# A change to a kernel

A Trainium2 kernel in raw Bass. Each change is traced through the code before it is run; then its result is given, and at the end why.

## The kernel

This version passes the check below. Parts that the changes do not touch are left out, as marked.

~~~python
import numpy as np
import concourse.bass as bass
from concourse import mybir
F32 = mybir.dt.float32
BF = mybir.dt.bfloat16
U32 = mybir.dt.uint32
ALU = mybir.AluOpType
ACT = mybir.ActivationFunctionType
AX = mybir.AxisListType.X
NB, NT, T = 4, 4, 512
NEG = -1e30
class Rec:
# ... lines 13 to 17 left out
        self.ap, self.free, self.banks = ap, [], banks
# ... lines 19 to 41 left out
        before = self.dmas[n - NDS] if n >= NDS else None
# ... lines 43 to 113 left out
    fr = (t[:, None] * inv[None]).astype(f)
# ... lines 115 to 121 left out
    c["rqa"], c["rqb"], c["rka"], c["rkb"] = tile(ca * s2), tile(sa * s2), tile(ca / s2), tile(sa / s2)
# ... lines 123 to 125 left out
    cl, sl, cu, su, tk = (np.zeros((128, 512)) for _ in range(5))
# ... lines 127 to 151 left out
        for _ in range(3):
# ... lines 153 to 165 left out
def _lay(v):
    f = np.float32
    o, cb, al, ar = _tables()
# ... lines 169 to 181 left out
        w1 = g("w1")
        o["w1" + s] = np.concatenate([pad(w1[:, h:h + 341].T, 384) for h in (0, 341)]).T
        b1 = g("b1")
# ... lines 185 to 189 left out
    wq, wk = v["L1_attn_Wq"], v["L1_attn_Wk"]
    q3, k3 = wq.reshape(128, 16, 8), wk.reshape(128, 16, 8)
# ... lines 192 to 195 left out
    u, vv = v["L1_attn_u"], v["L1_attn_v"]
# ... lines 197 to 229 left out
    for r in REG:
        src = cb if r == "cb" else o
# ... lines 232 to 237 left out
class Ring:
    def __init__(self, aps):
        self.s, self.n = [Slot(a) for a in aps], 0
    def next(self):
        self.n += 1
        return self.s[(self.n - 1) % len(self.s)]
def program(nc, A, out, stages):
# ... lines 245 to 249 left out
    tot = {r: offsets(r)[1] for r in REG}
    RA = enter(nc.sbuf_tensor("RA", [128, max(tot["ra"], tot["rb"] + 1536)], F32))
    RC = enter(nc.sbuf_tensor("RC", [128, max(tot["rc"], tot["rd"])], F32))
    CC = enter(nc.sbuf_tensor("CC", [128, tot["cc"]], F32))
    CB = enter(nc.sbuf_tensor("CB", [128, tot["cb"]], BF))
    XT = enter(nc.sbuf_tensor("XT", [128, NB, 516], F32))
    XK = enter(nc.sbuf_tensor("XK", [128, NB, T], F32))
    YB = enter(nc.sbuf_tensor("YB", [128, 2, T], F32))
    ST = enter(nc.sbuf_tensor("ST", [128, 2, 64], F32))
    ARN = 28100
    AR = enter(nc.sbuf_tensor("AR", [128, ARN], F32))
    PS = enter(nc.psum_tensor("PS", [128, 8, 512], F32))
# ... lines 262 to 266 left out
    W = {}
# ... lines 268 to 270 left out
    bank = [Slot(PS[:, i, :]) for i in range(8)]
    ident = W["id"]
    at = [0]
    def carve(*shape):
        n = int(np.prod(shape[1:]))
        a = AR[0:shape[0], at[0]:at[0] + n]
        at[0] += n
        assert at[0] <= ARN, at[0]
        if len(shape) == 3:
            a = a.rearrange("p (a b) -> p a b", a=shape[1])
        if len(shape) == 4:
            a = a.rearrange("p (a b c) -> p a b c", a=shape[1], b=shape[2])
        return a
    def t(fn, *d):
        return Q.add("t", lambda: fn(nc.tensor), *d)
    def v(fn, *d):
        return Q.add("v", lambda: fn(nc.vector), *d)
    def s(fn, *d):
        return Q.add("s", lambda: fn(nc.scalar), *d)
    def g(fn, *d):
        return Q.add("g", lambda: fn(nc.gpsimd), *d)
    def mm(o, l, r, start, stop, *d):
        return t(lambda e: e.matmul(o, l, r, start=start, stop=stop), *d)
    def tr(o, i, *d):
        return t(lambda e: e.transpose(o, i, ident), *d)
    def load(dst, src, *d):
        return Q.dma("y", lambda: nc.sync.dma_start(dst, src), *d)
    ld = {}
    ld["x"] = load(XK[:, :, :], A["x"].rearrange("p (b c) -> p b c", b=NB))
    ld["cc"] = load(CC[:, :], A["cc"])
    ld["cb"] = load(CB[:, :], A["cb"])
    n0 = sum(w for _, w in L_S0)
    n1 = sum(w for _, w in L_S1) + n0
    ra = tot["ra"]
# ... lines 305 to 311 stand in the diff
        bk = bank[b]
        for q in range(NT):
            r = tr(bk.ap[:, 128 * q:128 * q + 128], XK[:, b, 128 * q:128 * q + 128], ld["x"], ld["cc"])
        xt_ready[b] = v(lambda e, b=b, bk=bk: e.tensor_copy(XT[:, b, 0:512], bk.ap[:, :]), r)
        bk.free = [xt_ready[b]]
    Q.barrier()
    yring = Ring([YB[:, i, :] for i in range(2)])
    sring = Ring([ST[:, i, :] for i in range(2)])
    def norm_rows(y, st, dst, *d):
        for q in range(NT):
            r = v(lambda e, q=q: e.bn_stats(st[:, 6 * q:6 * q + 6], y[:, 128 * q:128 * q + 128]), d)
        for q in range(NT):
            r2 = v(lambda e, q=q: e.bn_aggr(st[:, 24 + 2 * q:26 + 2 * q], st[:, 6 * q:6 * q + 6]), r)
        ve = v(lambda e: e.tensor_scalar_add(st[:, 32:36], st[:, 25:32:2], 1e-5), r2)
        sd = s(lambda e: e.activation(st[:, 36:40], st[:, 32:36], ACT.Sqrt), ve)
        rs = v(lambda e: e.reciprocal(st[:, 40:44], st[:, 36:40]), sd)
        out = []
        for q in range(NT):
            out.append(v(lambda e, q=q: e.tensor_scalar(dst[:, 128 * q:128 * q + 128], y[:, 128 * q:128 * q + 128],
# ... lines 331 to 345 stand in the diff
        L1 = kind == 1
        KTb = [carve(128, 2, 512) if L1 else carve(128, 1, 512) for _ in range(2)]
        QTb = [carve(128, 4, 512) if L1 else carve(128, 1, 512) for _ in range(2 - L1)]
        vp = carve(128, 4 * 16, 32)
        Vp = vp.rearrange("p (k h) c -> p k h c", k=4)
        if L1:
            QKV = carve(128, 4, 128)
            TMP = QKV.rearrange("p a b -> p (a b)")
        qm = Ring([carve(128, 2 if L1 else 1, 512) for _ in range(2)])
        NBLK = 5 if L1 else 4
        PP = Ring([carve(128, NBLK * 128) for _ in range(3)])
        PT = Ring([carve(128, 4, NBLK * 128) for _ in range(5)])
        OG = [carve(128, 512) for _ in range(4)]
        on = carve(128, 512)
        OT = carve(128, 512)
        nm = Ring([carve(128, 2) for _ in range(6)])
        DEN = [carve(128, 4, 16) for _ in range(2)]
        RD = carve(128, 4, 16)
        if L1:
            SUP = [carve(128, 4, 16) for _ in range(2)]
            NMX = [carve(128, 4, 16) for _ in range(2)]
            VS = [carve(128, 4, 128) for _ in range(2)]
            LASTROW = carve(128, 16)
        if kind == 2:
# ... lines 370 to 374 left out
            lal = [load(alt, A["al"]), load(art, A["ar"])]
# ... lines 376 to 384 left out
        st = {"kt": [[], []], "qt": [[], []], "vp": [vz], "on": [], "OT": [], "rd": [], "den": [[], []], "nmx": [],
              "qkv": [], "vs": [[], []]}
        prep = {}
        def project(b):
            x = XT[:, b, 0:512]
            kt, qt = KTb[b % 2], QTb[0 if L1 else b % 2]
# ... lines 391 to 394 left out
            if not L1:
                wq = W["Wa"][:, 0:128] if kind == 0 else W["Wq2"]
                wk = W["Wa"][:, 128:256] if kind == 0 else W["Wk2"]
                wv = W["Wa"][:, 256:384] if kind == 0 else W["Wv2"]
                bq, bk_, bv = (W["baq"], W["bak"], W["bav"]) if kind == 0 else (W["bq2"], W["bk2"], W["bv2"])
# ... lines 400 to 405 left out
            else:
                for gi in range(2):
# ... lines 408 to 411 left out
                    for up in range(2):
                        xs = XT[:, b, up:512 + up]
# ... lines 414 to 416 left out
                        r1 = v(lambda e, gi=gi, cw=cw, o=o: e.scalar_tensor_tensor(
# ... lines 418 to 593 left out
        def post(b):
# ... lines 595 to 610 left out
            for q in range(NT):
                def piece(q=q):
# ... lines 613 to 617 left out
                    src = bk.ap.rearrange("p (h c) -> p h c", h=16)[:, :, 0:8]
# ... lines 619 to 636 left out
            def proj():
# ... lines 638 to 646 left out
                a = g(lambda e: e.tensor_tensor(y.ap.rearrange("p (q c) -> p q c", q=4),
                                                XK[:, b, :].rearrange("p (q c) -> p q c", q=4),
                                                W[wn[4]].unsqueeze(1).broadcast_to((128, 4, 128)), ALU.add),
                      y.free, xk_ready[b], lw)
                a = v(lambda e: e.tensor_tensor(y.ap, y.ap, bk.ap, ALU.add), a, r)
                bk.free = [a]
                box["a"], box["yr"] = a, y
            out.append(proj)
            def fin():
                d = finish(b, box["yr"].ap, bk, box["a"])
                box["yr"].free = [d]
            out.append(fin)
# ... lines 659 to 665 left out
        for n in range(len(units) + 2):
            new = n < len(units) and n % 64 == 0
            while turned <= (n - 1 if new else n - 2):
                back(turned)
                turned += 1
            if new:
                project(n // 64)
            if n < len(units):
                scores(n)
                expo(n)
        while later:
            later.pop(0)()
        Q.barrier()
    def stage1():
# ... lines 680 to 917 stand in the diff
        for i in range(k):
            o = dst if i == 0 else scr
            r = v(lambda e, i=i, o=o: e.tensor_scalar(o, W["io"][:, 0:n], idx[:, i:i + 1], wts[:, i:i + 1],
                                                      ALU.is_equal, ALU.mult), d, r)
            if i:
                r = v(lambda e: e.tensor_tensor(dst, dst, scr, ALU.add), r)
        return r
    def stage3():
        at[0] = 0
        GS = carve(128, 4, 8)
        MX = carve(128, 4, 8)
# ... lines 929 to 931 left out
        PW = carve(128, 4, 2)
        EE = carve(128, 4, 2)
        WE = [carve(128, 4, 8) for _ in range(2)]
        SL = Ring([carve(128, 512) for _ in range(3)])
        GG = Ring([carve(128, 2, 512) for _ in range(2)])
        lw = [ld[3], ld["cc"]]
# ... lines 938 to 940 left out
        for b in range(NB):
            x = XT[:, b, 0:512]
            we = WE[b % 2]
            bk = bank[7]
            for q in range(NT):
                r = mm(bk.ap[:, 8 * q:8 * q + 8], XT[:, b, 128 * q:128 * q + 128], W["Wg"], True, True, bk.free, lw,
                       xt_ready[b])
# ... lines 948 to 954 left out
            d1 = v(lambda e: e.tensor_tensor(EE[:, :, 0:1], MX[:, :, 1:2], MX[:, :, 0:1], ALU.subtract), m)
            e1 = s(lambda e: e.activation(EE[:, :, 1:2], EE[:, :, 0:1], ACT.Exp), d1)
            e2 = v(lambda e: e.tensor_scalar(EE[:, :, 0:1], EE[:, :, 1:2], 1.0, None, ALU.add), e1)
            e3 = v(lambda e: e.reciprocal(PW[:, :, 0:1], EE[:, :, 0:1]), e2)
# ... lines 959 to 964 left out
            prev = None
            for ex in range(8):
                gg = GG.next()
                for hc in range(2):
                    c0 = ex * 256 + hc * 128
                    ba, bb = bank[2 * (nb % 2)], bank[2 * (nb % 2) + 1]
                    nb += 1
                    r1 = mm(ba.ap, W["E1"][:, c0:c0 + 128], x, True, True, ba.free, lw, xt_ready[b])
                    r2 = mm(bb.ap, W["E2"][:, c0:c0 + 128], x, True, True, bb.free)
                    sl = SL.next()
# ... lines 975 to 979 left out
                by = bank[4 + ex % 3]
                for q in range(NT):
                    for hc in range(2):
                        c0 = (ex * 2 + hc) * 128
# ... lines 984 to 986 left out
                for q in range(NT):
                    src = XK[:, b, :] if ex == 0 else acc
                    qs = slice(128 * q, 128 * q + 128)
                    prev_q = v(lambda e, by=by, q=q, qs=qs, src=src, we=we, acc=acc, ex=ex: e.scalar_tensor_tensor(
# ... lines 991 to 997 left out
    def stage5():
        at[0] = 0
        H = [Ring([carve(128, 4, 512) for _ in range(2)]) for _ in range(3)]
        SL = Ring([carve(128, 512) for _ in range(3)])
# ... lines 1002 to 1047 left out
    def stage6():
# ... lines 1049 to 1055 left out
        OT = carve(128, 8, 512)
# ... lines 1057 to 1061 left out
        CP.free = [ld[7], ld[3]]
# ... lines 1063 to 1079 left out
        def values(b):
            for k in range(4):
                for hf in range(2):
                    bk = bank[6 + hf]
                    r = mm(bk.ap, XT[:, b, 128 * k:128 * k + 128], W["Wv3"][:, 512 * hf:512 * hf + 512], True, True,
                           bk.free, lw, xt_ready[b])
                    c = s(lambda e, k=k, hf=hf, bk=bk: e.activation(V[:, k, 512 * hf:512 * hf + 512], bk.ap, ACT.Copy),
                          r, vfree)
                    bk.free = [c]
            vrec[b] = c
# ... lines 1090 to 1093 left out
            def one():
                qz = QZ.next()
                bk = bank[6]
                r = mm(bk.ap, W["Wq3"][:, cs], x, True, True, bk.free, lw, xt_ready[b])
                q0 = v(lambda e: e.tensor_scalar(qz.ap[0:64, 0, :], bk.ap[0:64, :], 0.125, None, ALU.mult), r, qz.free, zr)
                q1 = v(lambda e: e.tensor_scalar(qz.ap[64:128, 1, :], bk.ap[64:128, :], 0.125, None, ALU.mult), r, zr)
                bk.free = [q1]
                P_["qz"], P_["q"] = qz, [q0, q1]
            def two():
                kv = KV.next()
                bk = bank[6]
                r = mm(bk.ap, W["Wk3"][:, cs], x, True, True, bk.free, lw, xt_ready[b])
                k0 = s(lambda e: e.activation(kv.ap[:, 0, :], bk.ap, ACT.Copy), r, kv.free)
                k1 = s(lambda e: e.activation(kv.ap[:, 1, :], bk.ap, ACT.Identity, bias=W["rk0"]), r)
                k2 = s(lambda e: e.activation(kv.ap[:, 2, :], bk.ap, ACT.Identity, bias=W["rk32"]), r)
                bk.free = [k2]
                P_["kv"], P_["k"] = kv, [k2]
            def three():
                bk = bank[6]
                qz = P_["qz"]
                for q in range(NT):
                    o = bk.ap[:, 66 * q:66 * q + 66]
                    mm(o, qz.ap[:, 0, 128 * q:128 * q + 128], W["rbd"], True, False, P_["q"], bk.free)
                    r = mm(o, qz.ap[:, 1, 128 * q:128 * q + 128], W["rbd"], False, True)
                cc = bk.ap[:, 0:264].rearrange("p (a e) -> p a e", e=33)
                f0 = v(lambda e: e.tensor_copy(CP.ap[:, :, 0:127], cc[:, :, 0:1].broadcast_to((128, 8, 127))), r, CP.free)
                f1 = v(lambda e: e.tensor_copy(CP.ap[:, :, 127:160], cc), r)
                f2 = s(lambda e: e.activation(CP.ap[:, :, 160:288], cc[:, :, 32:33].broadcast_to((128, 8, 128)),
                                              ACT.Copy), r, f1, CP.free)
                bk.free = [f2]
                z = zd.next()
                w1 = load(z.ap.rearrange("(p a c) -> p a c", p=128, a=8), CP.ap, f1, f2, z.free)
                CP.free = [w1]
                d = DD.next()
                src = bass.AP(z.ap.tensor, 127, [[2303, 128], [288, 8], [1, 160]])
                w2 = load(d.ap, src, w1, d.free)
                z.free = [w2]
                P_["d"], P_["dr"] = d, w2
                pair[b, c] = P_
# ... lines 1133 to 1237 left out
        def project(b):
            bk = bank[7]
            for q in range(NT):
                for c in range(8):
                    r = mm(bk.ap[:, 128 * q:128 * q + 128], OT[:, c, 128 * q:128 * q + 128],
                           W["Wo3"][:, 128 * c:128 * c + 128], c == 0, c == 7, [info["ot", b, i] for i in range(8)],
                           bk.free)
            for c in range(8):
                otfree[c] = [r]
            y = yring.next()
            a = g(lambda e: e.tensor_tensor(y.ap.rearrange("p (q c) -> p q c", q=4),
                                            XK[:, b, :].rearrange("p (q c) -> p q c", q=4),
                                            W["bo3"].unsqueeze(1).broadcast_to((128, 4, 128)), ALU.add),
                  y.free, xk_ready[b], lw)
            a = v(lambda e: e.tensor_tensor(y.ap, y.ap, bk.ap, ALU.add), a, r)
            bk.free = [a]
            y.free = [finish(b, y.ap, bk, a)]
# ... lines 1255 to 1286 left out
    def stage7():
# ... lines 1288 to 1291 left out
        MX = carve(128, 4, 8)
# ... lines 1293 to 1299 left out
        SU = carve(128, 4, 2)
        CT = carve(16, 512)
        SEL = carve(16, 1024)
        SL = Ring([carve(128, 512) for _ in range(2)])
# ... lines 1304 to 1310 left out
        for b in range(NB):
# ... lines 1312 to 1335 left out
            k3 = v(lambda e: e.tensor_tensor(m3, m3, ab, ALU.add), k2)
# ... lines 1337 to 1341 left out
            w1 = v(lambda e: e.tensor_reduce(SU[:, :, 0:1], MX[:, :, 0:4], AX, ALU.add), m)
            w2 = v(lambda e: e.tensor_scalar(SU[:, :, 0:1], SU[:, :, 0:1], 1e-6, None, ALU.add), w1)
# ... lines 1344 to 1355 left out
            for c in range(9):
                ba, bb = bank[2 * (nb % 2)], bank[2 * (nb % 2) + 1]
                wa = W["x1"][:, 128 * c:128 * c + 128] if c < 8 else W["y1"]
                wb = W["x3"][:, 128 * c:128 * c + 128] if c < 8 else W["y3"]
                r1 = mm(ba.ap, wa, x, True, True, ba.free, lw, xt_ready[b])
                r2 = mm(bb.ap, wb, x, True, True, bb.free)
                sl = SL.next()
                a = s(lambda e, sl=sl, ba=ba: e.activation(sl.ap, ba.ap, ACT.Silu), r1, sl.free)
                ba.free = [a]
                if c < 8:
                    bc = bank[4 + nb % 2]
                    r3 = mm(bc.ap, SEL[:, 128 * c:128 * c + 128], CT, True, True, bc.free, ct, lsel)
                    gu = GU.next()
                    m = v(lambda e, sl=sl, bb=bb, gu=gu: e.tensor_tensor(gu.ap, bb.ap, sl.ap, ALU.mult), r2, a, gu.free)
                    bb.free, sl.free = [m], [m]
                    m = v(lambda e, gu=gu, bc=bc, c=c, g9=g9: e.tensor_tensor(g9.ap[:, c, :], bc.ap, gu.ap, ALU.mult),
                          r3, m, g9.free)
                    bc.free, gu.free = [m], [m]
                else:
                    m = v(lambda e, sl=sl, bb=bb, c=c, g9=g9: e.tensor_tensor(g9.ap[:, c, :], bb.ap, sl.ap, ALU.mult),
                          r2, a, g9.free)
                    bb.free, sl.free = [m], [m]
                nb += 1
            ct_free = [r3]
            by = bank[6]
            for q in range(NT):
                for c in range(9):
                    wb = W["x2"][:, 128 * c:128 * c + 128] if c < 8 else W["y2"]
                    r = mm(by.ap[:, 128 * q:128 * q + 128], g9.ap[:, c, 128 * q:128 * q + 128], wb,
                           c == 0, c == 8, by.free, m)
            g9.free = [r]
            y = yring.next()
            a = v(lambda e, y=y, b=b: e.tensor_tensor(y.ap, by.ap, XK[:, b, :], ALU.add), r, y.free, xk_ready[b])
            by.free = [a]
            y.free = [finish(b, y.ap, bank[7], a)]
# ... lines 1391 to 1396 stand in the diff
            ld[7] = load(RC[:, 0:tot["rd"]], A["rd"], ld[3])
        STAGES[k]()
    fin = [load(out[:, 512 * b:512 * b + 512], XK[:, b, :], xk_ready[b]) for b in range(NB)]
    Q.add("y", lambda: nc.sync.nop(), fin, Q.dmas[-NDS:])
    Q.number()
    block = enter(nc.Block())
    @block.tensor
# ... lines 1404 to 1419 left out
def kernel(**inputs):
# ... lines 1421 to 1424 left out
    A = {n: nc.dram_tensor("in_" + n, a.shape, mybir.dt.from_np(a.dtype), kind="ExternalInput").ap()
# ... lines 1426 to 1431 left out
~~~

## The check

Each version is built for the chip and then run in the instruction-level simulator with its race detector on. The run must end, and the outputs must be finite and agree with the reference within bounds. A version can fail by a data race, a semaphore race, a deadlock, NaN or inf, wrong values, a read of memory that it has not written, or a refusal by the build. The simulator fills memory that was never written with NaN and refuses most reads of bytes that still belong to an earlier tile. The race detector takes semaphore waits and drains, with what follows from them, as order. Queue order serves between TensorE's matmuls and transposes, except in the row-tile case below; on another engine it does not order a compute instruction's write after an earlier compute instruction's read, whatever the distance. It also counts as data races, when nothing orders them, two engines on one PSUM bank and 32-partition quadrant, reads included; two matmuls from different row tiles of one tiling mode into one bank and quadrant; and two Pool instructions in which different Q7 cores both read or both write the same 16 partitions, the cores being counted from each operand's start partition. A wait on an engine's compute instruction covers its earlier compute instructions. Most reads of SBUF or PSUM bytes last written under another tensor's name are refused, padding included.

## Change 1, to the kernel above

~~~diff
--- before.py
+++ after.py
@@ -305,7 +305,6 @@
     ld[0] = load(RA[:, 0:n0], A["ra"][:, 0:n0])
     ld[1] = load(RA[:, n0:n1], A["ra"][:, n0:n1])
     ld[2] = load(RA[:, n1:ra], A["ra"][:, n1:ra])
-    ld[3] = load(RC[:, 0:tot["rc"]], A["rc"])
     xk_ready, xt_ready = [ld["x"]] * NB, [None] * NB
     z = v(lambda e: e.memset(XT[:, :, 512:516], 0.0))
     for b in range(NB):
@@ -331,15 +330,20 @@
                                                         st[:, 24 + 2 * q:25 + 2 * q], st[:, 40 + q:41 + q],
                                                         ALU.subtract, ALU.mult), rs))
         return out[-1]
-    def finish(b, y, bk, *d):
+    def normalise(b, y, *d):
         st = sring.next()
         done = norm_rows(y, st.ap, XK[:, b, :], d, st.free)
         st.free = [done]
         xk_ready[b] = done
+        return done
+    def turn_x(b, bk):
         for q in range(NT):
-            r = tr(bk.ap[:, 128 * q:128 * q + 128], XK[:, b, 128 * q:128 * q + 128], done, bk.free)
-        xt_ready[b] = s(lambda e: e.activation(XT[:, b, 0:512], bk.ap[:, :], ACT.Copy), r)
+            r = tr(bk.ap[:, 128 * q:128 * q + 128], XK[:, b, 128 * q:128 * q + 128], xk_ready[b], bk.free)
+        xt_ready[b] = s(lambda e: e.activation(XT[:, b, 0:512], bk.ap, ACT.Copy), r)
         bk.free = [xt_ready[b]]
+    def finish(b, y, bk, *d):
+        done = normalise(b, y, d)
+        turn_x(b, bk)
         return done
     def attention16(kind):
         at[0] = 0
@@ -680,238 +684,317 @@
         at[0] = 0
         HT = carve(128, NB, 576)
         X1 = carve(128, NB, T)
-        TB = [carve(128, 4, 64) for _ in range(4)]
-        KQ = Ring([carve(128, 1024) for _ in range(2)])
+        TB = [[carve(128, 4, 64) for _ in range(4)] for _ in range(2)]
+        KQ = Ring([carve(128, 1024) for _ in range(5)])
         SQ = carve(128, 1024)
-        TQ = carve(128, 1024)
-        QTt = [carve(128, 4, 128) for _ in range(2)]
+        TQ = Ring([carve(128, 1024) for _ in range(2)])
+        QTt = [carve(128, 2, 4, 128) for _ in range(2)]
         KTt = [carve(128, 4, 192) for _ in range(2)]
-        VV = [carve(128, 5, 512) for _ in range(1)]
-        PR = Ring([carve(128, 4, 192) for _ in range(3)])
-        PTt = Ring([carve(128, 4, 256) for _ in range(2)])
-        OTt = [carve(128, 4, 128) for _ in range(2)]
-        SM = [carve(128, 64) for _ in range(2)]
+        VV = [RC[:, 2560 * i:2560 * i + 2560].rearrange("p (a c) -> p a c", a=5) for i in range(2)]
+        PR = Ring([carve(128, 4, 192) for _ in range(4)])
+        PTt = Ring([carve(128, 512) for _ in range(2)])
+        OTt = [RC[:, 5120 + 512 * i:5632 + 512 * i].rearrange("p (a c) -> p a c", a=4) for i in range(2)]
+        SM = [carve(128, 4, 64) for _ in range(2)]
         HN = carve(128, 512)
         HNT = carve(128, 512)
         HID = carve(128, 3, 512)
         GL = carve(128, 512)
-        wt = [ld[1]]
-        cur = {"xt": list(xt_ready), "x1": [None] * NB}
-        st = {"ht": [[] for _ in range(NB)], "sq": [], "vv": [], "tabs": [], "hn": [], "hnt": [], "hid": [], "gl": [],
-              "qt": [[], []], "kt": [[], []], "ot": [[], []], "sm": [[], []]}
+        wt = ld[1]
+        cur = {"xt": list(xt_ready), "x1": [None] * NB, "tx": [None] * NB}
+        st = {"ht": [[] for _ in range(NB)], "sq": [], "vv": [[], []], "hn": [], "hnt": [], "hid": [], "gl": [],
+              "kq": [[], []], "qt": [[], []], "kt": [[], []], "ot": [[], []], "sm": [[], []], "ck": None}
         z0 = g(lambda e: e.memset(HT[:, :, 0:64], 0.0))
         z1 = v(lambda e: e.memset(HT[64:128, :, 64:65], 0.0))
-        def shift(b, src, dep):
-            r1 = g(lambda e: e.tensor_copy(HT[0:64, b, 64:576], src[0:64, 0:512]), dep, st["ht"][b])
+        zq = [v(lambda e, i=i: e.memset(QTt[i][:, :, :, :], 0.0)) for i in range(2)]
+        tn, gn = [0], [0]
+        def tbank():
+            tn[0] += 1
+            return bank[4 + tn[0] % 2]
+        def gbank():
+            gn[0] += 1
+            return bank[6 + gn[0] % 2]
+        tabs = []
+        for l in (0, 1):
+            for i, (a, q_) in enumerate((("rqa", "qs"), ("rqb", "qss"), ("rka", "ks"), ("rkb", "kss"))):
+                tabs.append(g(lambda e, i=i, a=a, q_=q_, l=l: e.tensor_tensor(
+                    TB[l][i], W[a].rearrange("p (t d) -> p t d", t=4),
+                    W[q_ + str(l)].unsqueeze(1).broadcast_to((128, 4, 64)), ALU.mult), wt))
+        def shift(b, dep):
+            src = XT[:, b, 0:512]
+            r1 = v(lambda e: e.tensor_copy(HT[0:64, b, 64:576], src[0:64, 0:512]), dep, st["ht"][b])
             r2 = s(lambda e: e.activation(HT[64:128, b, 65:576], src[64:128, 0:511], ACT.Copy), dep, st["ht"][b])
             return [r1, r2, z0, z1]
-        for l in (0, 1):
-            sl = str(l)
-            tabs = []
-            for i, (a, q_) in enumerate((("rqa", "qs"), ("rqb", "qss"), ("rka", "ks"), ("rkb", "kss"))):
-                tabs.append(g(lambda e, i=i, a=a, q_=q_, sl=sl: e.tensor_tensor(
-                    TB[i], W[a].rearrange("p (t d) -> p t d", t=4),
-                    W[q_ + sl].unsqueeze(1).broadcast_to((128, 4, 64)), ALU.mult), wt, st["tabs"]))
-            st["tabs"] = []
-            wq = W["wqkv" + sl]
-            for b in range(NB):
-                x_in = (XK[:, b, :] if l == 0 else X1[:, b, :])
-                sh = shift(b, XT[:, b, 0:512], cur["xt"][b])
+        def project(l, b, q, box):
+            wq = W["wqkv" + str(l)]
+            n = b % 2
+            if q == 0:
+                box["sh"] = shift(b, cur["xt"][b])
+            if q == 1:
                 for k in range(5):
                     m = 128 if k < 4 else 64
-                    bk = bank[6 + k % 2]
-                    r = mm(bk.ap[0:m, :], HT[:, b, 128 * k:128 * k + m], wq[:, 1024:1536], True, True, sh, bk.free, wt)
-                    vr = s(lambda e, k=k, m=m, bk=bk: e.activation(VV[0][0:m, k, :], bk.ap[0:m, :], ACT.Copy), r, st["vv"])
-                    bk.free = [vr]
-                pv_last = []
-                for q in range(NT):
-                    u = q % 2
-                    kq = KQ.next()
-                    sm = SM[u]
-                    xs = HT[:, b, 64 + 128 * q:192 + 128 * q]
-                    rot = []
-                    for w in range(2):
-                        bk = bank[6 + w]
-                        r = mm(bk.ap, xs, wq[:, 512 * w:512 * w + 512], True, True, sh, bk.free, wt)
-                        sq = s(lambda e, bk=bk, w=w: e.activation(SQ[:, 512 * w:512 * w + 512], bk.ap, ACT.Square),
-                               r, st["sq"])
-                        A_, B_ = TB[2 * w], TB[2 * w + 1]
-                        cs = A_[:, q, :].unsqueeze(1).broadcast_to((128, 8, 64))
-                        p3 = bk.ap.rearrange("p (h d) -> p h d", h=8)
-                        d3 = kq.ap[:, 512 * w:512 * w + 512].rearrange("p (h d) -> p h d", h=8)
-                        t3 = TQ[:, 512 * w:512 * w + 512].rearrange("p (h d) -> p h d", h=8)
-                        a1 = v(lambda e, p3=p3, d3=d3, cs=cs: e.tensor_tensor(d3, p3, cs, ALU.mult), sq, kq.free, tabs)
-                        a2 = v(lambda e, q=q, p3=p3, t3=t3, B_=B_: e.tensor_tensor(
-                            t3[:, :, 0:32], p3[:, :, 32:64], B_[:, q, 0:32].unsqueeze(1).broadcast_to((128, 8, 32)),
-                            ALU.mult), st["sq"])
-                        a3 = v(lambda e, q=q, p3=p3, t3=t3, B_=B_: e.tensor_tensor(
-                            t3[:, :, 32:64], p3[:, :, 0:32], B_[:, q, 32:64].unsqueeze(1).broadcast_to((128, 8, 32)),
-                            ALU.mult), a2)
-                        bk.free = [a3]
-                        rot.append((a3, sq))
-                    a4 = g(lambda e, kq=kq: e.tensor_tensor(kq.ap, kq.ap, TQ, ALU.add), rot[0][0], rot[1][0])
-                    n1 = v(lambda e, sm=sm: e.tensor_reduce(sm[:, 0:16], SQ.rearrange("p (h d) -> p h d", h=16), AX,
-                                                            ALU.add), rot[0][1], rot[1][1], st["sm"][u])
-                    n2 = s(lambda e, sm=sm: e.activation(sm[:, 0:16], sm[:, 0:16], ACT.Sqrt), n1)
-                    n3 = v(lambda e, sm=sm: e.tensor_scalar(sm[:, 0:16], sm[:, 0:16], 1e-12, None, ALU.max), n2)
-                    n4 = v(lambda e, sm=sm: e.reciprocal(sm[:, 16:32], sm[:, 0:16]), n3)
-                    n5 = v(lambda e, sm=sm: e.tensor_scalar(sm[:, 32:40], sm[:, 16:24], 8.0, None, ALU.mult), n4)
-                    n6 = v(lambda e, sm=sm: e.tensor_scalar(sm[:, 40:48], sm[:, 16:24], -8.0, None, ALU.mult), n4)
-                    k3 = kq.ap[:, 512:1024].rearrange("p (h d) -> p h d", h=8)
-                    a5 = g(lambda e, k3=k3, sm=sm: e.tensor_tensor(
-                        k3, k3, sm[:, 24:32].unsqueeze(2).broadcast_to((128, 8, 64)), ALU.mult), a4, n4)
-                    st["sq"] = [n1, a4]
-                    bq, bk = bank[6], bank[7]
-                    for c in range(4):
-                        r = tr(bq.ap[:, 128 * c:128 * c + 128], kq.ap[:, 128 * c:128 * c + 128], a5, bq.free)
-                    cq = s(lambda e, u=u: e.activation(QTt[u].rearrange("p a c -> p (a c)"), bq.ap, ACT.Copy),
-                           r, st["qt"][u])
-                    bq.free = [cq]
-                    for c in range(4):
-                        r = tr(bk.ap[:, 128 * c:128 * c + 128], kq.ap[:, 512 + 128 * c:640 + 128 * c], a5, bk.free)
-                    kq.free = [r]
-                    ck0 = v(lambda e, u=u, bk=bk: e.tensor_copy(KTt[u][:, :, 64:192], bk.ap.rearrange("p (a c) -> p a c", a=4)),
-                            r, st["kt"][u])
-                    bk.free = [ck0]
-                    if q == 0:
-                        ck1 = g(lambda e, u=u: e.memset(KTt[u][:, :, 0:64], 0.0), st["kt"][u])
-                    else:
-                        ck1 = g(lambda e, u=u: e.tensor_copy(KTt[u][:, :, 0:64], KTt[1 - u][:, :, 128:192]),
-                                st["kt"][u], prev_ck0)
-                    prev_ck0 = ck0
-                    last_e = []
-                    pvs = []
-                    for hf in range(2):
-                        B0 = 2 * hf
-                        fr = bank[B0].free
-                        for hh in range(4):
-                            h = 4 * hf + hh
-                            p0 = 64 * (h % 2)
-                            o = PS[:, B0 + hh % 2, 192 * (hh // 2):192 * (hh // 2) + 192]
-                            mm(o, QTt[u][p0:p0 + 64, h // 2, :], KTt[u][p0:p0 + 64, h // 2, :], True, False,
-                               cq, ck0, ck1, fr)
-                            r = mm(o, W["idb"], W["loc0" if q == 0 else "loc"], False, True, ld["cb"])
-                        S4 = PS[:, B0:B0 + 2, 0:384].rearrange("p a (b c) -> p a b c", b=2)
-                        m1 = v(lambda e, S4=S4, sm=sm, hf=hf: e.tensor_reduce(
-                            sm[:, 48 + 4 * hf:52 + 4 * hf].rearrange("p (b a) -> p a b", a=2), S4, AX, ALU.max), r)
-                        m2 = v(lambda e, sm=sm, hf=hf: e.tensor_tensor(sm[:, 48 + 4 * hf:52 + 4 * hf],
-                                                                      sm[:, 48 + 4 * hf:52 + 4 * hf],
-                                                                      sm[:, 40 + 4 * hf:44 + 4 * hf], ALU.mult), m1, n6)
-                        p = PR.next()
-                        for hh in range(4):
-                            h = 4 * hf + hh
-                            o = PS[:, B0 + hh % 2, 192 * (hh // 2):192 * (hh // 2) + 192]
-                            e1 = s(lambda e, o=o, p=p, hh=hh, h=h, sm=sm: e.activation(
-                                p.ap[:, hh, :], o, ACT.Exp, bias=sm[:, 48 + h:49 + h], scale=sm[:, 32 + h:33 + h],
-                                accum_out=sm[:, 56 + h:57 + h]), m2, n5, p.free)
-                        bank[B0].free = [e1]
-                        e2 = v(lambda e, sm=sm, hf=hf: e.reciprocal(sm[:, 56 + 4 * hf:60 + 4 * hf],
-                                                                    sm[:, 56 + 4 * hf:60 + 4 * hf]), e1)
-                        e3 = g(lambda e, p=p, sm=sm, hf=hf: e.tensor_tensor(
-                            p.ap, p.ap, sm[:, 56 + 4 * hf:60 + 4 * hf].unsqueeze(2).broadcast_to((128, 4, 192)),
-                            ALU.mult), e2)
-                        pt = PTt.next()
-                        tb = bank[4 + hf]
-                        for hh in range(4):
-                            r = tr(tb.ap[:, 128 * hh:128 * hh + 128], p.ap[:, hh, 0:128], e3, tb.free)
-                        c1 = v(lambda e, pt=pt, tb=tb: e.tensor_copy(pt.ap[:, :, 0:128],
-                                                                     tb.ap.rearrange("p (a c) -> p a c", a=4)), r, pt.free)
-                        for hh in range(4):
-                            r = tr(tb.ap[0:64, 128 * hh:128 * hh + 128], p.ap[:, hh, 128:192], c1)
-                        p.free = [r]
-                        c2 = s(lambda e, pt=pt, tb=tb: e.activation(pt.ap[0:64, :, 128:256],
-                                                                    tb.ap[0:64, :].rearrange("p (a c) -> p a c", a=4),
-                                                                    ACT.Copy), r, pt.free)
-                        tb.free = [c2]
-                        bo = bank[6]
-                        for hh in range(4):
-                            h = 4 * hf + hh
-                            o = bo.ap[64 * (h % 2):64 * (h % 2) + 64, 128 * (h // 2):128 * (h // 2) + 128]
-                            mm(o, VV[0][:, q, 64 * h:64 * h + 64], pt.ap[:, hh, 0:128], True, False, c1, c2,
-                               bo.free, vr)
-                            r = mm(o, VV[0][0:64, q + 1, 64 * h:64 * h + 64], pt.ap[0:64, hh, 128:256], False, True)
-                        pt.free = [r]
-                        co = v(lambda e, u=u, hf=hf: e.tensor_copy(OTt[u][:, 2 * hf:2 * hf + 2, :],
-                                                                   bo.ap[:, 256 * hf:256 * hf + 256].rearrange(
-                                                                       "p (a c) -> p a c", a=2)), r, st["ot"][u])
-                        bo.free = [co]
-                        pvs.append(co)
-                    st["qt"][u] = [r]
-                    st["kt"][u] = [r]
-                    st["sm"][u] = [e3, r]
-                    by = bank[7]
-                    for c in range(4):
-                        r = mm(by.ap[:, 0:128], OTt[u][:, c, :], W["wo" + sl].rearrange("p (a c) -> p a c", a=4)[:, c, :],
-                               c == 0, c == 3, pvs, by.free)
-                    st["ot"][u] = [r]
-                    tq = slice(128 * q, 128 * q + 128)
-                    xr = v(lambda e, b=b, tq=tq, x_in=x_in: e.tensor_tensor(X1[:, b, tq], x_in[:, tq], by.ap[:, 0:128],
-                                                                      ALU.add), r, cur["x1"][b], xk_ready[b])
-                    by.free = [xr]
-                st["vv"] = [r]
-                st["ht"][b] = [r]
-                st["tabs"] = [xr]
+                    bk = gbank()
+                    r = mm(bk.ap[0:m, :], HT[:, b, 128 * k:128 * k + m], wq[:, 1024:1536], True, True, box["sh"],
+                           bk.free, wt)
+                    c = s(lambda e, k=k, m=m, bk=bk: e.activation(VV[n][0:m, k, :], bk.ap[0:m, :], ACT.Copy),
+                          r, st["vv"][n])
+                    bk.free = [c]
+                box["v"] = c
+            xs = HT[:, b, 64 + 128 * q:192 + 128 * q]
+            tq, kq = TQ.next(), KQ.next()
+            box["k", q] = kq
+            sqs, a3s = [], []
+            for w in range(2):
+                bk = gbank()
+                r = mm(bk.ap, xs, wq[:, 512 * w:512 * w + 512], True, True, box["sh"], bk.free, wt)
+                sq = s(lambda e, bk=bk, w=w: e.activation(SQ[:, 512 * w:512 * w + 512], bk.ap, ACT.Square),
+                       r, st["sq"])
+                sqs.append(sq)
+                A_, B_ = TB[l][2 * w], TB[l][2 * w + 1]
+                p3 = bk.ap.rearrange("p (h d) -> p h d", h=8)
+                d3 = kq.ap[:, 512 * w:512 * w + 512].rearrange("p (h d) -> p h d", h=8)
+                t3 = tq.ap[:, 512 * w:512 * w + 512].rearrange("p (h d) -> p h d", h=8)
+                cs = A_[:, q, :].unsqueeze(1).broadcast_to((128, 8, 64))
+                v(lambda e, p3=p3, d3=d3, cs=cs: e.tensor_tensor(d3, p3, cs, ALU.mult), sq, kq.free, tabs)
+                v(lambda e, p3=p3, t3=t3, B_=B_: e.tensor_tensor(
+                    t3[:, :, 0:32], p3[:, :, 32:64], B_[:, q, 0:32].unsqueeze(1).broadcast_to((128, 8, 32)),
+                    ALU.mult), tq.free)
+                a3 = v(lambda e, p3=p3, t3=t3, B_=B_: e.tensor_tensor(
+                    t3[:, :, 32:64], p3[:, :, 0:32], B_[:, q, 32:64].unsqueeze(1).broadcast_to((128, 8, 32)),
+                    ALU.mult))
+                bk.free = [a3]
+                a3s.append(a3)
+            a4 = g(lambda e: e.tensor_tensor(kq.ap, kq.ap, tq.ap, ALU.add), a3s)
+            tq.free = [a4]
+            n1 = v(lambda e: e.tensor_reduce(SM[n][:, q, 0:16], SQ.rearrange("p (h d) -> p h d", h=16), AX, ALU.add),
+                   sqs, st["sm"][n])
+            st["sq"] = [n1]
+            box["kq", q] = a4
+            if q == 3:
+                sm = SM[n]
+                n2 = s(lambda e: e.activation(sm[:, :, 0:16], sm[:, :, 0:16], ACT.Sqrt), n1)
+                n3 = v(lambda e: e.tensor_scalar(sm[:, :, 0:16], sm[:, :, 0:16], 1e-12, None, ALU.max), n2)
+                n4 = v(lambda e: e.reciprocal(sm[:, :, 16:32], sm[:, :, 0:16]), n3)
+                n5 = v(lambda e: e.tensor_scalar(sm[:, :, 32:40], sm[:, :, 16:24], 8.0, None, ALU.mult), n4)
+                n6 = v(lambda e: e.tensor_scalar(sm[:, :, 40:48], sm[:, :, 16:24], -8.0, None, ALU.mult), n4)
+                box["n"] = [n5, n6]
+        def turn(l, b, q, box):
+            n, u = b % 2, q % 2
+            kq = box["k", q].ap
+            k3 = kq[:, 512:1024].rearrange("p (h d) -> p h d", h=8)
+            a5 = g(lambda e: e.tensor_tensor(k3, k3, SM[n][:, q, 24:32].unsqueeze(2).broadcast_to((128, 8, 64)),
+                                             ALU.mult), box["kq", q], box["n"])
+            bq = tbank()
+            for c in range(4):
+                r = tr(bq.ap[:, 128 * c:128 * c + 128], kq[:, 128 * c:128 * c + 128], box["kq", q], bq.free)
+            q4 = bq.ap.rearrange("p (a c) -> p a c", a=4)
+            c0 = s(lambda e: e.activation(QTt[u][0:64, 0, :, :], q4[0:64], ACT.Copy), r, st["qt"][u], zq)
+            c1 = s(lambda e: e.activation(QTt[u][64:128, 1, :, :], q4[64:128], ACT.Copy), r, st["qt"][u], zq)
+            bq.free = [c1]
+            bk = tbank()
+            for c in range(4):
+                r = tr(bk.ap[:, 128 * c:128 * c + 128], kq[:, 512 + 128 * c:640 + 128 * c], a5, bk.free)
+            box["k", q].free = [r]
+            ck0 = v(lambda e: e.tensor_copy(KTt[u][:, :, 64:192], bk.ap.rearrange("p (a c) -> p a c", a=4)),
+                    r, st["kt"][u])
+            bk.free = [ck0]
+            if q == 0:
+                ck1 = v(lambda e: e.memset(KTt[u][:, :, 0:64], 0.0), st["kt"][u])
+            else:
+                prev = st["ck"]
+                ck1 = v(lambda e: e.tensor_copy(KTt[u][:, :, 0:64], KTt[1 - u][:, :, 128:192]), st["kt"][u], prev)
+                st["kt"][1 - u] = st["kt"][1 - u] + [ck1]
+            st["ck"] = ck0
+            box["t", q] = [c0, c1, ck0, ck1]
+        def scores(l, b, q, hf, box):
+            n, u = b % 2, q % 2
+            sm = SM[n][:, q, :]
+            bs = [bank[2 * hf], bank[2 * hf + 1]]
+            for hh in range(4):
+                h = 4 * hf + hh
+                o = bs[hh // 2].ap[:, 192 * (hh % 2):192 * (hh % 2) + 192]
+                mm(o, QTt[u][:, h % 2, h // 2, :], KTt[u][:, h // 2, :], True, False, box["t", q], bs[hh // 2].free)
+                r = mm(o, W["idb"], W["loc0" if q == 0 else "loc"], False, True, ld["cb"])
+            if hf:
+                st["qt"][u], st["kt"][u] = [r], [r]
+            S4 = PS[:, 2 * hf:2 * hf + 2, 0:384].rearrange("p a (b c) -> p a b c", b=2)
+            m1 = v(lambda e: e.tensor_reduce(sm[:, 48 + 4 * hf:52 + 4 * hf].rearrange("p (a b) -> p a b", a=2), S4, AX,
+                                             ALU.max), r)
+            m2 = v(lambda e: e.tensor_tensor(sm[:, 48 + 4 * hf:52 + 4 * hf], sm[:, 48 + 4 * hf:52 + 4 * hf],
+                                             sm[:, 40 + 4 * hf:44 + 4 * hf], ALU.mult), m1, box["n"])
+            p = PR.next()
+            for hh in range(4):
+                h = 4 * hf + hh
+                o = bs[hh // 2].ap[:, 192 * (hh % 2):192 * (hh % 2) + 192]
+                e1 = s(lambda e, o=o, hh=hh, h=h: e.activation(
+                    p.ap[:, hh, :], o, ACT.Exp, bias=sm[:, 48 + h:49 + h], scale=sm[:, 32 + h:33 + h],
+                    accum_out=sm[:, 56 + h:57 + h]), m2, p.free)
+            bs[0].free = bs[1].free = [e1]
+            e2 = v(lambda e: e.reciprocal(sm[:, 56 + 4 * hf:60 + 4 * hf], sm[:, 56 + 4 * hf:60 + 4 * hf]), e1)
+            e3 = g(lambda e: e.tensor_tensor(
+                p.ap, p.ap, sm[:, 56 + 4 * hf:60 + 4 * hf].unsqueeze(2).broadcast_to((128, 4, 192)), ALU.mult), e2)
+            if q == 3 and hf:
+                st["sm"][n] = [e3]
+            box["p", q, hf] = (p, e3)
+        def values(l, b, q, hf, box):
+            n, u = b % 2, q % 2
+            p, e3 = box["p", q, hf]
+            pt = PTt.next()
+            ptf = pt.ap
+            tb = tbank()
+            for hh in range(4):
+                r = tr(tb.ap[:, 128 * hh:128 * hh + 128], p.ap[:, hh, 0:128], e3, tb.free)
+            c1 = v(lambda e: e.tensor_copy(ptf[:, 0:512], tb.ap), r, pt.free)
+            tb.free = [c1]
+            t2 = tbank()
+            for hh in range(4):
+                r = tr(t2.ap[0:64, 128 * hh:128 * hh + 128], p.ap[:, hh, 128:192], t2.free)
+            p.free = [r]
+            p2 = PT2.next()
+            c2 = s(lambda e: e.activation(p2.ap[0:64, :], t2.ap[0:64, :], ACT.Copy), r, p2.free)
+            t2.free = [c2]
+            bo = gbank()
+            for hh in range(4):
+                h = 4 * hf + hh
+                o = bo.ap[64 * (h % 2):64 * (h % 2) + 64, 128 * (hh // 2):128 * (hh // 2) + 128]
+                mm(o, VV[n][:, q, 64 * h:64 * h + 64], ptf[:, 128 * hh:128 * hh + 128], True, False, c1, c2,
+                   bo.free, box["v"])
+                r = mm(o, VV[n][0:64, q + 1, 64 * h:64 * h + 64], p2.ap[0:64, 128 * hh:128 * hh + 128], False, True)
+            pt.free, p2.free = [r], [r]
+            if q == 3 and hf:
+                st["vv"][n] = [r]
+            co = v(lambda e: e.tensor_copy(OTt[u][:, 2 * hf:2 * hf + 2, :],
+                                           bo.ap[:, 0:256].rearrange("p (a c) -> p a c", a=2)), r, st["ot"][u])
+            bo.free = [co]
+            box["o", q, hf] = co
+        def out_(l, b, q, box):
+            u = q % 2
+            by = gbank()
+            x_in = XK[:, b, :] if l == 0 else X1[:, b, :]
+            for c in range(4):
+                r = mm(by.ap[:, 0:128], OTt[u][:, c, :],
+                       W["wo" + str(l)].rearrange("p (a c) -> p a c", a=4)[:, c, :],
+                       c == 0, c == 3, box["o", q, 0], box["o", q, 1], by.free)
+            st["ot"][u] = [r]
+            tq = slice(128 * q, 128 * q + 128)
+            xr = v(lambda e: e.tensor_tensor(X1[:, b, tq], x_in[:, tq], by.ap[:, 0:128], ALU.add),
+                   r, cur["tx"][b], cur["x1"][b] if l else None, xk_ready[b])
+            by.free = [xr]
+            if q == 3:
                 cur["x1"][b] = xr
-                bk = bank[6]
-                for q in range(NT):
-                    r = tr(bk.ap[:, 128 * q:128 * q + 128], X1[:, b, 128 * q:128 * q + 128], xr, bk.free)
-                c = s(lambda e, b=b, bk=bk: e.activation(XT[:, b, 0:512], bk.ap, ACT.Copy), r)
+                bk = gbank()
+                for k in range(NT):
+                    r = tr(bk.ap[:, 128 * k:128 * k + 128], X1[:, b, 128 * k:128 * k + 128], xr, bk.free)
+                c = s(lambda e: e.activation(XT[:, b, 0:512], bk.ap, ACT.Copy), r)
                 bk.free = [c]
-                cur["xt"][b] = c
-            for b in range(NB):
-                sh = shift(b, XT[:, b, 0:512], cur["xt"][b])
-                bk = bank[0]
+                cur["xt"][b] = cur["tx"][b] = c
+        def layer(l, b):
+            sl = str(l)
+            box = {}
+            def one():
+                sh = shift(b, cur["xt"][b])
+                bk = gbank()
                 for q in range(NT):
                     r = tr(bk.ap[:, 128 * q:128 * q + 128], HT[:, b, 64 + 128 * q:192 + 128 * q], sh, bk.free)
+                st["ht"][b] = [r]
                 sg = sring.next()
-                hr = s(lambda e, bk=bk: e.activation(GL, bk.ap, ACT.Copy), r, st["gl"])
+                hr = s(lambda e: e.activation(GL, bk.ap, ACT.Copy), r, st["gl"])
                 bk.free = [hr]
                 dn = norm_rows(GL, sg.ap, HN, hr, sg.free, st["hn"])
                 sg.free = [dn]
                 st["gl"] = [dn]
-                bk = bank[1]
+                box["dn"] = dn
+            def two():
+                bk = gbank()
                 for q in range(NT):
-                    r = tr(bk.ap[:, 128 * q:128 * q + 128], HN[:, 128 * q:128 * q + 128], dn, bk.free)
+                    r = tr(bk.ap[:, 128 * q:128 * q + 128], HN[:, 128 * q:128 * q + 128], box["dn"], bk.free)
                 st["hn"] = [r]
-                hn = v(lambda e, bk=bk, sl=sl: e.tensor_scalar(HNT, bk.ap, W["lg" + sl], W["lb" + sl], ALU.mult, ALU.add),
-                       r, st["hnt"])
-                bk.free = [hn]
-                for c in range(3):
-                    ba, bg = bank[2 + 2 * (c % 2)], bank[3 + 2 * (c % 2)]
-                    rg = mm(bg.ap, W["w1" + sl][:, 384 + 128 * c:512 + 128 * c], HNT, True, True, hn, bg.free)
-                    r = mm(ba.ap, W["w1" + sl][:, 128 * c:128 * c + 128], HNT, True, True, hn, ba.free)
-                    gl = s(lambda e, bg=bg, c=c, sl=sl: e.activation(GL, bg.ap, ACT.Gelu, bias=W["b1" + sl][:, 3 + c:4 + c]),
+                box["hn"] = v(lambda e: e.tensor_scalar(HNT, bk.ap, W["lg" + sl], W["lb" + sl], ALU.mult, ALU.add),
+                              r, st["hnt"])
+                bk.free = [box["hn"]]
+            def three(c):
+                def f():
+                    bg, ba = gbank(), gbank()
+                    rg = mm(bg.ap, W["w1" + sl][:, 384 + 128 * c:512 + 128 * c], HNT, True, True, box["hn"], bg.free)
+                    r = mm(ba.ap, W["w1" + sl][:, 128 * c:128 * c + 128], HNT, True, True, ba.free)
+                    gl = s(lambda e: e.activation(GL, bg.ap, ACT.Gelu, bias=W["b1" + sl][:, 3 + c:4 + c]),
                            rg, st["gl"])
                     bg.free = [gl]
-                    h = v(lambda e, ba=ba, c=c, sl=sl: e.scalar_tensor_tensor(HID[:, c, :], ba.ap, W["b1" + sl][:, c:c + 1],
-                                                                       GL, ALU.add, ALU.mult), r, gl, st["hid"])
+                    h = v(lambda e: e.scalar_tensor_tensor(HID[:, c, :], ba.ap, W["b1" + sl][:, c:c + 1],
+                                                           GL, ALU.add, ALU.mult), r, gl, st["hid"])
                     st["gl"] = [h]
                     ba.free = [h]
-                st["hnt"] = [r]
-                bk = bank[6]
+                    box["h"] = h
+                    if c == 2:
+                        st["hnt"] = [r]
+                return f
+            def four():
+                bk = gbank()
                 for q in range(NT):
                     for c in range(3):
                         r = mm(bk.ap[:, 128 * q:128 * q + 128], HID[:, c, 128 * q:128 * q + 128],
-                               W["w2" + sl].rearrange("p (a c) -> p a c", a=3)[:, c, :], c == 0, c == 2, h, bk.free)
+                               W["w2" + sl].rearrange("p (a c) -> p a c", a=3)[:, c, :], c == 0, c == 2,
+                               box["h"], bk.free)
                 st["hid"] = [r]
-                st["ht"][b] = [r]
-                xb = g(lambda e, b=b, sl=sl: e.tensor_tensor(
+                xb = g(lambda e: e.tensor_tensor(
                     X1[:, b, :].rearrange("p (q c) -> p q c", q=4), X1[:, b, :].rearrange("p (q c) -> p q c", q=4),
-                    W["b2" + sl].unsqueeze(1).broadcast_to((128, 4, 128)), ALU.add), cur["x1"][b])
-                x2 = v(lambda e, b=b, bk=bk: e.tensor_tensor(X1[:, b, :], X1[:, b, :], bk.ap, ALU.add), xb, r)
+                    W["b2" + sl].unsqueeze(1).broadcast_to((128, 4, 128)), ALU.add), cur["x1"][b], cur["tx"][b])
+                x2 = v(lambda e: e.tensor_tensor(X1[:, b, :], X1[:, b, :], bk.ap, ALU.add), xb, r)
                 bk.free = [x2]
                 cur["x1"][b] = x2
-                if l == 0:
-                    bk = bank[7]
+                box["x2"] = x2
+                if l:
+                    y = yring.next()
+                    a = v(lambda e: e.tensor_tensor(y.ap, XK[:, b, :], X1[:, b, :], ALU.add), x2, y.free)
+                    done = normalise(b, y.ap, a)
+                    y.free = [done]
+            def five():
+                bk = gbank()
+                if l:
+                    turn_x(b, bk)
+                else:
                     for q in range(NT):
-                        r = tr(bk.ap[:, 128 * q:128 * q + 128], X1[:, b, 128 * q:128 * q + 128], x2, bk.free)
-                    c = s(lambda e, b=b, bk=bk: e.activation(XT[:, b, 0:512], bk.ap, ACT.Copy), r)
+                        r = tr(bk.ap[:, 128 * q:128 * q + 128], X1[:, b, 128 * q:128 * q + 128], box["x2"], bk.free)
+                    c = s(lambda e: e.activation(XT[:, b, 0:512], bk.ap, ACT.Copy), r)
                     bk.free = [c]
-                    cur["xt"][b] = c
-                else:
-                    y = yring.next()
-                    a = v(lambda e, b=b, y=y: e.tensor_tensor(y.ap, XK[:, b, :], X1[:, b, :], ALU.add), x2, y.free)
-                    y.free = [finish(b, y.ap, bank[7], a)]
+                    cur["xt"][b] = cur["tx"][b] = c
+            return [one, two, three(0), three(1), three(2), four, five]
+        PT2 = Ring([carve(64, 512) for _ in range(2)])
+        seq = [(l, b) for l in (0, 1) for b in range(NB)]
+        boxes = {0: {}}
+        for q in range(NT):
+            project(0, 0, q, boxes[0])
+        turn(0, 0, 0, boxes[0])
+        work = []
+        N = 4 * len(seq)
+        for n in range(N + 1):
+            if n < N:
+                si, q = n // 4, n % 4
+                l, b = seq[si]
+                box = boxes[si]
+                scores(l, b, q, 0, box)
+                if work:
+                    work.pop(0)()
+                scores(l, b, q, 1, box)
+            if n:
+                pl, pb = seq[(n - 1) // 4]
+                pbox, pq = boxes[(n - 1) // 4], (n - 1) % 4
+                values(pl, pb, pq, 0, pbox)
+            if n < N and si + 1 < len(seq):
+                boxes.setdefault(si + 1, {})
+                project(*seq[si + 1], q, boxes[si + 1])
+            if n + 1 < N:
+                turn(*seq[(n + 1) // 4], (n + 1) % 4, boxes[(n + 1) // 4])
+            if n:
+                values(pl, pb, pq, 1, pbox)
+                out_(pl, pb, pq, pbox)
+                if work:
+                    work.pop(0)()
+                if pq == 3:
+                    while work:
+                        work.pop(0)()
+                    work = layer(pl, pb)
+        while work:
+            work.pop(0)()
         Q.barrier()
     def pick(dst, scores, n, k, wts, scr, idx, *d):
         r = None
@@ -1391,6 +1474,8 @@
         Q.barrier()
     STAGES = {0: lambda: attention16(0), 2: lambda: attention16(1), 4: lambda: attention16(2), 1: stage1, 3: stage3, 5: stage5, 6: stage6, 7: stage7}
     for k in stages:
+        if k >= 2 and 3 not in ld:
+            ld[3] = load(RC[:, 0:tot["rc"]], A["rc"])
         if k >= 3 and 4 not in ld:
             ld[4] = ld[5] = ld[6] = load(RA[:, 0:tot["rb"]], A["rb"], ld[0], ld[1], ld[2])
         if k >= 4 and 7 not in ld:
~~~

### Trace

1. Hunks in order.
   - The early `ld[3]` into RC goes.
   - `finish` splits into `normalise` and `turn_x`.
   - stage1 is rewritten. It doubles the TB sets, gives KQ 5 slots and TQ 2, zero-pads QTt, and puts VV and OTt in RC columns 0..6143. SM becomes per block, PT2 is new, banks 0-3 hold scores, 4-5 serve `tbank`, 6-7 serve `gbank`, and a software pipeline runs over 32 units.
   - `ld[3]` is issued before the first stage with `k >= 2`.

2. Space. HT 2304, X1 2048, TB 2048, KQ 5120, SQ 1024, TQ 2048, QTt 2048, KTt 1536, PR 3072, PTt 1024, SM 512, HN, HNT and GL 1536, HID 1536, PT2 1024: together 26880 of 28100 columns, or 107520 of 112400 bytes. In RC, `5632 + 512` ends at 6144. Stage 3 waits `ld[3]` for E1 and E2 (8*256 columns each) and a third table of 16 blocks of 128, plus Wg, so RC appears wide enough; the layout itself is left out.

3. Does the late load race with stage 1's reads of VV? `load(RC..., A["rc"])` names no dependency and follows stage 1's `Q.barrier()`, whose body is left out. The existing `ld[7]` overwrites RC after stage 3 with only `ld[3]` named, so the load queue must be held by the `Q.barrier()` at stage 3's end for the passing version to be clean. Stages 0 and 1 print no RC weight (`wt = ld[1]`). attention16's weight wait is left out.

4. Deferred lambdas: could one pick up a later value? `Q.add` stores `lambda: fn(...)`. In `project` the loop lambdas bind `bk`, `w`, `k`, `m`, `p3`, `d3`, `t3`, `cs`, `B_`; `q`, `kq`, `tq` and `n` are fixed for the call. `scores` binds `o`, `hh`, `h`. In `values`, `tb`, `t2` and `bo` have separate names. The layer pieces are separate functions, each with its own `bk` (or `bg` and `ba`), and `three(c)` is a factory. Matmul operands are evaluated at once. No stale name.

5. KQ. Prologue projections fill slots 0-3. At n=0 the new projection takes slot 4; at n=1 slot 0, whose `.free` was set by `turn(0,0,0)`. In general projection 4+n reuses unit n-1's slot, and that unit was turned in iteration n-2. The free record is the last K transpose, after `a5`, and queue order on TensorE covers the Q transposes before it.

6. SM, SQ, TQ. `n1` waits `st["sm"][n]`, the last `e3` of the block two back, set at q=3, hf=1 before the new block starts projecting. `e3` follows `e2`, `e1`, `m2`, `n6`, so same-engine reuse on VectorE is ordered through a wait, not only by queue position. `sq` waits `n1`; the writes of `tq` wait `a4`. Each half of SQ and `sm[:, :, 0:16]` is written for all q before `n2`.

7. KTt and QTt. Unit n+1 is turned in iteration n, waiting on the scores of unit n-1. The halo copy `ck1` reads `KTt[1 - u]`, and VectorE later overwrites that. Does queue order alone stand there? `st["kt"][1 - u] + [ck1]` is the closer: unit n+2's `ck0` waits that list, and the intervening `scores(n+1)` resets only the other parity. QTt's zero halves come from `zq`, which `c0` and `c1` wait on; each copy fills 64 rows of its own slot, so K=128 against both heads' keys gives the single head's product.

8. Scores. Head hh goes to bank `hh // 2`, column 192*(hh % 2). `S4` as (a, b) gives 2a+b, matching `(a b)` in `sm`; it formerly needed a swap. Two groups share a bank, but the first is stopped before the second starts, and `first_mm` clears bits rather than data, as the Trainium skill's PSUM page states. Row tiles of 64 are gone here. Both banks' `.free` is `e1`, after `m1` through `m2`, so TensorE, VectorE and ScalarE never meet on one bank.

9. PR, PT and output. `scores(n)` takes PR slots 2n and 2n+1 modulo 4; unit n-2 left them in iteration n-1's `values`. `c1` reads a fully written bank; `c2` reads only the 64 rows written. In `bo`, a K=128 matmul and a K=64 matmul at row 0 share a bank: differing tile sizes, not two row tiles of one mode. Chunk `2*hf + hh//2` with row half `h % 2` matches the copy of `bo.ap[:, 0:256]` into OTt. `st["ot"][u]` protects OTt.

10. VV. V for block si+1 is projected at q=1, iteration 4si+1. The buffer's previous user, si-1, issues its last `values` in iteration 4si, after `project(..., 0)` but before iteration 4si+1, so `st["vv"][n]` is current. Row 4 is filled for 64 partitions and read for 64.

11. HT and XT. `layer.one` rewrites HT after the projection matmuls read it; `st["ht"][b]` is not set by `project`. Is that open? `dep` is `cur["xt"][b]`, the copy `c` in `out_`, which waits transposes queued after all those matmuls on TensorE; the wait covers them. That same chain orders XT's ScalarE read in `shift` before `c` writes XT, since TensorE waited `box["sh"]`.

12. Layer timing. layer(0,0) is made at n=4; two pops in each of n=5..7 and one at n=8 finish its seven pieces. project(1,0) starts at n=12. layer(0,3) is made at n=16 and done by n=20; project(1,3) starts at n=24. Each thus reads the layer-0 `five` copy. At n=16 the older work is flushed first, and the tail loop drains the last layer.

13. X1, XK, GL. `xb` waits `cur["tx"][b]`, the copy after the transposes reading X1. Layer 1's `xr` waits both `x1` and `tx`. `normalise` writes XK after the read in `a`, through the chain bn_stats, Sqrt, reciprocal. GL passes `hr`, `dn`, `gl`, `h` by `st["gl"]`. `turn_x` waits `xk_ready[b]`, set just before.

14. Banks 4-7 and deadlock. Every `tbank` or `gbank` user records its reader in `.free` before the next call can return that bank; `three` takes 6 and 7 together with both frees waited. All dependencies are on records already queued, so no cycle forms. Pool operands all start at partition 0.

15. Weighing. No ordering, index or space fault follows from the printed lines. The riskiest new access is the `rc` load over VV and OTt in RC, closed by the `Q.barrier()` at stage 1's end, as `ld[7]` relies on the one at stage 3's end. The halo copy is next, closed by `st["kt"][1 - u] + [ck1]`. Residual risk lies in the unseen `lw` of attention16 and RC's width. The forecast is a pass.

Verdict before the run: it passes the check (chance of passing: 83 in 100).

### Result

The version passed the check.

## Why change 1 passed

A near version failed with a data race:

~~~text
RaceCondition: Single-core race (core 0)
WRITE(AR) without proper synchronization with prior op READ(AR) which is PE instruction #1629, but this WRITE is only synchronized with PE instructions through #1628.
Prior Instruction I-2236 :  PE Matmult out=[dt.float32@PS_set+2560:[[4096, 128], [1, 128]]] in=[dt.float32@CC_set:[[160, 128], [1, 128]], dt.float32@AR_set+18176:[[28100, 128], [1, 128]]] start_tensor_calc=True stop_tensor_calc=True is_transpose=True tile_size=(128, 128) tile_position=(0, 0) 
[cut]
~~~

From that version to this one (the hunks that bear on the fault; 6 others are left out):

~~~diff
--- before.py
+++ after.py
@@ -692,5 +692,5 @@
         KTt = [carve(128, 4, 192) for _ in range(2)]
         VV = [RC[:, 2560 * i:2560 * i + 2560].rearrange("p (a c) -> p a c", a=5) for i in range(2)]
-        PR = Ring([carve(128, 4, 192) for _ in range(3)])
+        PR = Ring([carve(128, 4, 192) for _ in range(4)])
         PTt = Ring([carve(128, 512) for _ in range(2)])
         OTt = [RC[:, 5120 + 512 * i:5632 + 512 * i].rearrange("p (a c) -> p a c", a=4) for i in range(2)]
~~~

The easiest break is the probability ring PR. `scores(n)` takes two slots before `values` of unit n-1 is queued, so the slots of units n-1 and n must all be distinct. With four slots, unit n takes 2n and 2n+1 modulo 4. Their last reader is unit n-2, whose `values` ran in iteration n-1 and set `p.free = [r]`, so Exp's wait on `p.free` is current. The line that keeps this right is `PR = Ring([carve(128, 4, 192) for _ in range(4)])`.

The near version has `range(3)`. Then `scores(n, 1)` reuses the slot of unit n-1's first half, whose transposes are only queued afterwards, and its `p.free` is stale. The message fits. The carves before PR sum to 18176, so `AR_set+18176` is slot 0, head 0, and `PS_set+2560` is bank 5, which `tbank` gives first in every `values`. The unnamed write is very likely Exp: through `m2` it waits for the last score matmul, and the next TensorE instruction is that transpose, just as "only synchronized with PE instructions through #1628" says of #1629.

The deciding rule, from the message, is that a write must be ordered after another engine's earlier read of the same bytes, here by a wait. The code shows that the wait did not exist.

On a chip. No chip run of this version is shown, and a pass in the simulator leaves that open.

The trace in hindsight. The forecast was right. Step 9 decided it: "`scores(n)` takes PR slots 2n and 2n+1 modulo 4; unit n-2 left them in iteration n-1's `values`", which recounts correctly. The carve total of 26880, the projection schedule in steps 5 and 10 and the pops in step 12 also hold. Step 9 never asks what a smaller ring would do, though its count answers that. Step 2 rested on RC's unseen width, step 3 on the left-out body of `Q.barrier()` and on attention16's unseen weight wait, which step 15 names as `lw`; the pass settles these for the simulator only.

To carry over. When a software pipeline queues a ring's next writers before its older readers, count the slots taken between a slot's `next()` and the line that sets its `free`. If the ring has too few slots, the wait uses a stale record.
